# A change to a kernel

A Trainium2 kernel in Tile for eight cores. Each change is traced through the code before it is run; then its result is given, and at the end why.

## The inputs

From the reference program:

~~~python
kernel_name = 'mk_sandwich_d1_jaxref_r4_f94bd4'
~~~

The reference program's inputs, by name, type and shape, before any split over the cores:

~~~text
L0_attn_hidden_states: bfloat16 [4, 1024, 256]
L0_attn_Wq: bfloat16 [256, 256]
L0_attn_Wk: bfloat16 [256, 256]
L0_attn_Wv: bfloat16 [256, 256]
L0_attn_Wb: bfloat16 [4, 256]
L0_attn_conv_q: bfloat16 [256, 4]
L0_attn_conv_k: bfloat16 [256, 4]
L0_attn_conv_v: bfloat16 [256, 4]
L0_attn_fir_s: bfloat16 [4, 64, 3]
L0_attn_fir_m: bfloat16 [4, 64, 15]
L0_attn_fir_l: bfloat16 [4, 64, 63]
L0_attn_gate_w: bfloat16 [4, 5, 256]
L0_attn_gate_b: bfloat16 [4, 5]
L0_attn_log_temp: bfloat16 [4, 1]
L0_attn_eps_param: bfloat16 [4, 1]
L0_attn_norm_w: bfloat16 [64]
L0_attn_Wo: bfloat16 [256, 256]
L0_ffn_W_r: bfloat16 [256, 256]
L0_ffn_W_k: bfloat16 [256, 256]
L0_ffn_W_v: bfloat16 [256, 256]
L0_ffn_mu_r: bfloat16 [256]
L0_ffn_mu_k: bfloat16 [256]
~~~

## The kernel

This version passes the check below. Parts that the changes do not touch are left out, as marked.

~~~python
import ml_dtypes
import numpy as np
import concourse.bass as bass
from concourse import mybir
from concourse.kernels.custom_comms.operand import get_peer_info
from concourse.libnrt import PhysicalAddress, logical_to_physical_core_id
AF = mybir.ActivationFunctionType
OP = mybir.AluOpType
F32 = mybir.dt.float32
BF = mybir.dt.bfloat16
AX = mybir.AxisListType.X
def input_shard_spec():
    return {"L0_attn_hidden_states": (("core_a", "core_b"), None, None)}
def _consts():
    eye = np.eye(128, dtype=np.float32)
    r = np.arange(64)
    t2 = lambda m: np.tile(m.astype(np.float32), (2, 1))
    parts = {"ident": eye, "dmin": t2(np.where(np.eye(64) > 0, -1.0, 1e4)), "mu": t2(r[:, None] <= r[None, :])}
    for k in range(6):
        b = 2 ** k
        m = (r[:, None] // (2 * b) == r[None, :] // (2 * b)) & ((r[:, None] // b) % 2 == 1) & ((r[None, :] // b) % 2 == 0)
        if k == 0:
            parts["n0"] = t2(-(m + np.eye(64)))
            parts["n0t"] = t2(-(m.T + np.eye(64)))
        else:
            parts["m%d" % k] = t2(-(m + np.eye(64)))
    q = np.arange(128)
    same = q[:, None] // 64 == q[None, :] // 64
    parts["ma"] = (same & (q[:, None] <= q[None, :])).astype(np.float32)
    parts["ca"] = (q[:, None] <= q[None, :]).astype(np.float32)
    parts["mb"] = parts.pop("ma")
    parts["sel"] = np.stack([q < 64, q >= 64], 1) / 64.0
    z = np.zeros((128, 64))
    parts["s0"] = np.concatenate([z, t2(np.eye(64))], 1)
    off, cols, n = {}, [], 0
    for k, v in parts.items():
        off[k] = (n, v.shape[1])
        n += v.shape[1]
        cols.append(v)
    return np.concatenate(cols, 1).astype(ml_dtypes.bfloat16), off
def kernel(tc, ins, outs):
    nc = tc.nc
    I = {k.replace("L0_attn_", "").replace("L0_ffn_", "f_"): v for k, v in ins.items()}
    x, out = I["hidden_states"], outs[0]
    tab_np, coff = _consts()
    tab = nc.inline_tensor(tab_np, name="ctab")
    flag_np = np.zeros((2, 128, 1), np.float32)
    flag_np[1] = 1.0
    ftab = nc.inline_tensor(flag_np, name="ftab")
    NCOL = tab_np.shape[1]
    groups = [list(range(8))]
    with (
        tc.sbuf_pool(name="sb", bufs=1) as sb,
        tc.tile_pool(name="dr", bufs=1, space=bass.MemoryType.DRAM) as dr,
        tc.psum_pool(name="pp", bufs=1) as pp,
    ):
        def T(shape, dt=BF, name=None, tag=None, bufs=None):
            if tag:
                return sb.tile(shape, dt, name=name, tag=tag, bufs=bufs)
            return sb.tile(shape, dt, name=name)
        def PS(shape=(128, 512), dt=F32, tag="g", w=0):
            t = pp.tile(list(shape), dt, name=tag, tag=tag, bufs=4)
            n = int(np.prod(shape[1:]))
            for _ in range(w):
                P.matmul(t[:].rearrange("p a b -> p (a b)") if len(shape) == 3 else t[:], zz[:, 0:shape[0]], zz[:, 0:n], start=True, stop=True)
            return t
        V, S, G, P = nc.vector, nc.scalar, nc.gpsimd, nc.tensor
        cst = T([128, 4], F32, name="cst")
        for n, val in enumerate((1e-5, 1e-6, 1.0, 0.0)):
            V.memset(cst[:, n:n + 1], val)
        ct = T([128, NCOL], name="ct")
        xs = T([128, 4, 256], name="xs")
        xh = T([128, 256], name="xh")
        fl = T([128, 1], F32, name="fl")
        wq, wk, wv, wo, wr, wkf, wvf = (T([128, 2, 256], name="w%d" % n) for n in range(7))
        cv = T([128, 3, 2, 4], name="cv")
        def loadw(t, nm, eng):
            eng.dma_start(out=t[:], in_=I[nm][:].rearrange("(a p) d -> p a d", p=128))
        def loadcv(n, nm, eng):
            eng.dma_start(out=cv[:, n], in_=I[nm][:].rearrange("(a p) j -> p a j", p=128))
        pid = nc.sync.partition_id()
        pidv = nc.vector.partition_id()
        half = pid % 2
        nc.scalar.dma_start(out=ct[:, 0:128], in_=tab[:, 0:128])
        loadcv(1, "conv_k", nc.scalar)
        loadw(wk, "Wk", nc.scalar)
        nc.scalar.dma_start(out=xh[:], in_=x[0, 384:512])
        loadcv(2, "conv_v", nc.gpsimd)
        loadw(wv, "Wv", nc.gpsimd)
        loadcv(0, "conv_q", nc.gpsimd)
        loadw(wq, "Wq", nc.gpsimd)
        for k in range(2):
            nc.sync.dma_start(out=xs[:, 2 * k:2 * k + 2], in_=x[0, bass.ds(half * 512 + 256 * k, 256)].rearrange("(a p) d -> p a d", p=128))
        nc.sync.dma_start(out=fl[:], in_=ftab[bass.ds(half, 1)].rearrange("o p f -> (o p) f"))
        def C(k):
            o, n = coff[k]
            return ct[:, o:o + n]
        ident = C("ident")
        wg = T([24, 256], name="wg")
        nc.sync.dma_start(out=wg[0:20], in_=I["gate_w"].rearrange("h f d -> (h f) d"))
        nc.sync.dma_start(out=wg[20:24], in_=I["Wb"][:, :])
        prm = T([128, 32], name="prm")
        nc.sync.dma_start(out=prm[:, 0:20], in_=I["gate_b"].rearrange("h f -> (h f)").unsqueeze(0).to_broadcast([128, 20]))
        nc.sync.dma_start(out=prm[:, 20:24], in_=I["log_temp"].rearrange("h f -> (h f)").unsqueeze(0).to_broadcast([128, 4]))
        nc.sync.dma_start(out=prm[:, 24:28], in_=I["eps_param"].rearrange("h f -> (h f)").unsqueeze(0).to_broadcast([128, 4]))
        zz = T([128, 512], name="zz")
        V.memset(zz[:], 0.0)
        fpad = T([128, 2, 3, 93], name="fpad")
        V.memset(fpad[:], 0.0)
        for n, (nm, kk) in enumerate((("fir_s", 3), ("fir_m", 15), ("fir_l", 63))):
            nc.sync.dma_start(out=fpad[:, :, n, 78 - kk:78], in_=I[nm][:].rearrange("h v j -> (h v) j").rearrange("(a p) j -> p a j", p=128))
        nc.sync.dma_start(out=ct[:, 128:], in_=tab[:, 128:])
        for t, nm in ((wo, "Wo"), (wr, "f_W_r"), (wkf, "f_W_k"), (wvf, "f_W_v")):
            loadw(t, nm, nc.sync)
        mus = T([128, 2, 2], name="mus")
        nc.sync.dma_start(out=mus[:, 0], in_=I["f_mu_r"].rearrange("(a p) -> p a", p=128))
        nc.sync.dma_start(out=mus[:, 1], in_=I["f_mu_k"].rearrange("(a p) -> p a", p=128))
        nw = T([128, 1], name="nw")
        nc.sync.dma_start(out=nw[0:64], in_=I["norm_w"][:].unsqueeze(1))
        nc.sync.dma_start(out=nw[64:128], in_=I["norm_w"][:].unsqueeze(1))
        dum = T([128, 1], F32, name="dum")
        S.activation(dum[:], cst[:, 2:3], AF.Sqrt)
        def rsq(outt, var, **k):
            S.activation(outt, var, AF.Sqrt, bias=cst[:, 0:1], **k)
            V.reciprocal(outt, outt)
        E = mybir.EngineType
        rows = [slice(0, 64), slice(64, 128)]
        ub = lambda a, n=8: a.unsqueeze(1).to_broadcast([128, n, a.shape[1]])
        hd = lambda a: a.rearrange("p (h d) -> p h d", d=64)
        bc = lambda a: a.unsqueeze(2).to_broadcast([128, 4, 64])
        cvf = T([128, 3, 2, 4], F32, name="cvf")
        dg = T([128, 3, 2, 4, 128], name="dg")
# ... lines 133 to 137 left out
        WC = {1: T([128, 2, 4, 256], name="WC1")}
        PJ = {n: T([128, 2, 640], name="PJ%d" % n) for n in (0, 2)}
        WT = {n: T([128, 2, 256], name="WT%d" % n) for n in (0, 2)}
# ... lines 141 to 143 left out
        fD = dr.tile([93, 768], BF, name="fD")
# ... lines 145 to 147 left out
        pD = dr.tile([4, 512, 3], BF, name="pD")
# ... lines 149 to 156 left out
        vD = dr.tile([576, 256], BF, name="vD")
# ... lines 158 to 160 left out
        KV = T([128, 4, 2, 256], name="KV")
        KT = T([128, 2, 512], name="KT")
# ... lines 163 to 165 left out
        PV = T([128, 4, 256], name="PV")
        QT = T([128, 2, 512], name="QT")
# ... lines 168 to 174 left out
        DT = T([128, 8, 128], name="DT")
        for t in [DT] + XtE:
            V.memset(t[:], 0.0)
        HS = T([128, 8, 64], name="HS")
        nW = T([128, 4, 256], name="nW")
        U = T([128, 4, 256], name="U")
        RT = T([128, 2, 512], name="RT")
        RC = T([128, 2, 512], name="RC")
# ... lines 183 to 185 left out
        sin = T([128, 2, 64], name="sin")
        xt = lambda i: xh[:] if i == 0 else xs[:, i - 1]
        hcol = lambda hp, par: slice(128 * hp + 64 * par, 128 * hp + 64 * par + 64)
        def diag(n, c):
            for j in range(4):
                G.tensor_scalar(dg[:, n, c, j], ident, cvf[:, n, c, j:j + 1], None, op0=OP.mult)
        def foldw_mm(n, w, c, d):
            ps = PS((128, 4, 128), tag="f")
            P.matmul(ps[:], w[:, c, 128 * d:128 * d + 128], dg[:, n, c], start=True, stop=True)
            return ps
        def foldw_ev(n, c, d, ps, cp):
            cp(WC[n][:, d, :, 128 * c:128 * c + 128], ps[:])
        def conv(ps, n, c0, m):
            for j in range(4):
                for d in range(2):
                    P.matmul(ps[:], hT[:, d, c0 + j:c0 + j + m], WC[n][:, d, j], start=j + d == 0, stop=j + d == 4)
        def conv_k(i):
            ps = PS((128, 256))
            conv(ps, 1, 128 * (i + 1) - 3, 128)
            return ps
        vps = {}
        def proj(n, h0):
            for c in range(2):
                ps = vps["p", n, c] = PS(tag="f")
                for d in range(2):
                    P.matmul(ps[:], WT[n][:, d, 128 * c:128 * c + 128], hT[:, d, 128:640], start=d == 0, stop=d == 1)
            ps = vps["p", n, 2] = PS((128, 2, 128 - h0), tag="f")
            for c in range(2):
                for d in range(2):
                    P.matmul(ps[:, c], WT[n][:, d, 128 * c:128 * c + 128], hT[:, d, h0:128], start=d == 0, stop=d == 1)
        def proj_ev(n, c, cp, h0=0):
            if c < 2:
                cp(PJ[n][:, c, 128:640], vps["p", n, c][:])
            else:
                cp(PJ[n][:, :, h0:128], vps["p", n, 2][:])
        def tap(ps, n, c, t0, m):
            for j in range(4):
                P.matmul(ps, PJ[n][:, c, t0 + j:t0 + j + m], dg[:, n, c, j], start=j == 0, stop=j == 3)
        def conv2(n, k, c):
            if c == 0:
                vps["cv", n, k] = PS((128, 2, 256), tag="f")
            for a in range(2):
                tap(vps["cv", n, k][:, a, 128 * c:128 * c + 128], n, c, 128 * (2 * k + a + 1) - 3, 128)
        def conv_vh():
            vps["vh"] = PS((64, 256), tag="f")
            for c in range(2):
                tap(vps["vh"][:, 128 * c:128 * c + 128], 2, c, 61, 64)
        def silu_vh():
            S.activation(vh[:], vps["vh"][:], AF.Silu)
            nc.sync.dma_start(out=vD[0:64], in_=vh[:])
        def silu_v(k):
            S.activation(qkv[:, 2 * k:2 * k + 2, 512:768], vps["cv", 2, k][:], AF.Silu)
            nc.sync.dma_start(out=vD[64 + 256 * k:320 + 256 * k].rearrange("(a p) d -> p a d", p=128), in_=qkv[:, 2 * k:2 * k + 2, 512:768])
        def xw_load(k):
            nc.sync.dma_start(out=xw[0:78, 16 * k:16 * k + 16], in_=bass.AP(vD[:].tensor, vD[:].offset + 512 + 65536 * k, [[256, 78], [16 * 256, 16], [1, 256]]))
        def v_scaled(i):
            G.tensor_tensor(hd(KV[:, i, 1]), hd(qkv[:, i, 512:768]), bc(sc[:, i, 4:8]), OP.mult)
        def silu_q(k):
            S.activation(qkv[:, 2 * k:2 * k + 2, 0:256], vps["cv", 0, k][:], AF.Silu)
        def sq_q(i):
            G.tensor_tensor(sq[:, i, 0:256], qkv[:, i, 0:256], qkv[:, i, 0:256], OP.mult)
        def red_q(i):
            V.tensor_reduce(t12[:, i], hd(sq[:, i, 0:256]), axis=AX, op=OP.add)
        def fir(rr):
            ps = PS((128, 8, 48), tag="f")
            for ch in range(8):
                for h in range(4):
                    c = 64 * h + 8 * rr + ch
                    P.matmul(ps[32 * h:32 * h + 32, ch], xw[0:78, :, c], Tt[:, :, :, c], start=True, stop=True, tile_position=(0, 32 * h))
            vps["fir", rr] = ps
        def fir_ev(rr):
            V.tensor_tensor(z[:, :, :, 8 * rr:8 * rr + 8].rearrange("p f t c -> p c t f"), vps["fir", rr][:].rearrange("p c (t f) -> p c t f", f=3),
                            pg[:].unsqueeze(1).to_broadcast([128, 8, 16, 3]), OP.mult)
        def fir_ev2(rr):
            zr = T([128, 8, 48], name="zr%d" % rr, tag="zr", bufs=2)
            S.copy(zr[:], vps["fir", rr][:])
            G.tensor_tensor(z[:, :, :, 8 * rr:8 * rr + 8].rearrange("p f t c -> p c t f"), zr[:].rearrange("p c (t f) -> p c t f", f=3),
                            pg[:].unsqueeze(1).to_broadcast([128, 8, 16, 3]), OP.mult)
        def z_add(c0, c1, eng):
            for f in (1, 2):
                eng.tensor_tensor(z[:, 0, :, c0:c1], z[:, 0, :, c0:c1], z[:, f, :, c0:c1], OP.add)
        def wprep(n, w=None):
            w = w or (wo, wr, wkf, wvf)[n]
            ps = PS((128, 2, 256), BF, tag="f")
            for d in range(2):
                for c in range(2):
                    P.transpose(ps[:, d, 128 * c:128 * c + 128], w[:, c, 128 * d:128 * d + 128], ident)
            vps["w", n] = ps
        def wfin(n):
            ps = vps["w", n]
            if n == 0:
                for d in range(2):
                    S.activation(wof[:, d], ps[:, d], AF.Copy, scale=nwf[:, 0:1], accum_out=wom[:, d:d + 1])
                G.tensor_scalar(wom[:], wom[:], 1.0 / 256, None, op0=OP.mult)
                for d in range(2):
                    G.tensor_scalar(woT[:, d], wof[:, d], wom[:, d:d + 1], None, op0=OP.subtract)
            elif n == 3:
                S.activation(wvT[:], ps[:], AF.Copy, scale=0.5)
            else:
                if n == 2:
                    S.copy(wraw[:, n - 1], ps[:])
                for d in range(2):
                    for m in range(2):
                        G.tensor_scalar(FW[n - 1][m][:, d], wraw[:, n - 1, d], muf[:, m, n - 1, d:d + 1], None, op0=OP.mult)
        nwf = T([128, 1], F32, name="nwf")
        wof = T([128, 2, 256], F32, name="wof")
# ... lines 292 to 296 left out
        FW = [[T([128, 2, 256], name="fw%d%d" % (n, m)) for m in range(2)] for n in range(2)]
        Gr = T([128, 8, 64], name="Gr")
        with tc.manual_schedule(engines={E.PE, E.Activation, E.DVE, E.Pool}):
# ... lines 300 to 303 left out
            for j in range(4):
                V.tensor_scalar(dg[:, 1, 0, j], ident, cvf[:, 1, 0, j:j + 1], None, op0=OP.mult)
            for j in range(4):
                S.activation(dg[:, 1, 1, j], ident, AF.Copy, scale=cvf[:, 1, 1, j:j + 1])
            G.tensor_copy(cvf[:, 2], cv[:, 2])
            diag(2, 0)
# ... lines 310 to 313 left out
            fw = {(1, c, d): foldw_mm(1, wk, c, d) for c in range(2) for d in range(2)}
            V.bn_stats(st[:, 0], xt(0))
            V.bn_stats(st[:, 1], xt(1))
            V.bn_aggr(mv[:, 0], st[:, 0])
            V.bn_stats(st[:, 2], xt(2))
            V.bn_aggr(mv[:, 1], st[:, 1])
            V.bn_aggr(mv[:, 2], st[:, 2])
            foldw_ev(1, 0, 0, fw[1, 0, 0], S.copy)
            wprep(2, wv)
            S.activation(rs[:, 0:3], mv[:, 0:3, 1], AF.Sqrt, bias=cst[:, 0:1])
            foldw_ev(1, 0, 1, fw[1, 0, 1], S.copy)
            gps = PS((128, 2, 24), BF)
            for d in range(2):
                P.transpose(gps[:, d], wg[:, 128 * d:128 * d + 128], ident[:24, :24])
            V.bn_stats(st[:, 3], xt(3))
            V.reciprocal(rs[:, 0:3], rs[:, 0:3])
            V.bn_stats(st[:, 4], xt(4))
            V.tensor_tensor(rs[:, 0:1], rs[:, 0:1], fl[:], OP.mult)
            V.bn_aggr(mv[:, 3], st[:, 3])
            V.bn_aggr(mv[:, 4], st[:, 4])
            S.activation(rs[:, 3:5], mv[:, 3:5, 1], AF.Sqrt, bias=cst[:, 0:1])
            foldw_ev(1, 1, 0, fw[1, 1, 0], S.copy)
            hps = {}
            def hbT(i):
                V.tensor_scalar(hb[:, i], xt(i), mv[:, i, 0:1], rs[:, i:i + 1], op0=OP.subtract, op1=OP.mult)
                ps = hps[i] = PS((128, 2, 128), BF)
                for d in range(2):
                    P.transpose(ps[:, d], hb[:, i, 128 * d:128 * d + 128], ident)
            def hTc(i, cp):
                cp(hT[:, :, 128 * i:128 * i + 128], hps[i][:])
            hbT(1)
            hbT(0)
            V.reciprocal(rs[:, 3:5], rs[:, 3:5])
            hbT(2)
            hTc(1, S.copy)
# ... lines 349 to 358 left out
            def logits(i):
                for d in range(2):
                    P.matmul(lg[:, i], hT[:, d, 128 * (i + 1):128 * (i + 2)], wgT[:, d], start=d == 0, stop=d == 1)
            for i in range(4):
                logits(i)
            V.tensor_scalar(ep[:], prm[:, 24:28], 0.0, 0.2, op0=OP.max, op1=OP.min)
            S.activation(itmp[:], prm[:, 20:24], AF.Exp, scale=-1.0)
            kps = [conv_k(0)]
            V.tensor_scalar(e1[:], ep[:], -5.0, 1.0, op0=OP.mult, op1=OP.add)
            V.tensor_copy(lgs[:], lg[:])
            S.activation(kb[:, :, 4:8], lgs[:, :, 20:24], AF.Tanh, scale=0.5)
            S.copy(WT[2][:], vps["w", 2][:])
            b45 = lambda a: a.unsqueeze(1).to_broadcast([128, 4, 4]).unsqueeze(3).to_broadcast([128, 4, 4, 5])
            V.tensor_tensor(pr[:].rearrange("p a h f -> p a (h f)"), lgs[:, :, 0:20], prm[:, 0:20].unsqueeze(1).to_broadcast([128, 4, 20]), OP.add)
            V.tensor_tensor(pr[:], pr[:], b45(itmp[:]), OP.mult)
            V.tensor_reduce(red[:], pr[:], axis=AX, op=OP.max)
            V.tensor_tensor(pr[:], pr[:], red[:].unsqueeze(3).to_broadcast([128, 4, 4, 5]), OP.subtract)
            S.activation(pr[:], pr[:], AF.Exp)
            V.tensor_scalar(kb[:, :, 4:8], kb[:, :, 4:8], 0.5, 0.5, op0=OP.mult, op1=OP.add)
            kps.append(conv_k(1))
            kps.append(conv_k(2))
            V.tensor_copy(WT[0][:], vps["w", 0][:])
            kps.append(conv_k(3))
            def k_silu(i):
                S.activation(qkv[:, i, 256:512], kps[i][:], AF.Silu)
            def k_sq(i):
                V.tensor_tensor(sq[:, i, 256:512], qkv[:, i, 256:512], qkv[:, i, 256:512], OP.mult)
            def k_red(i):
                V.tensor_reduce(kb[:, i, 0:4], hd(sq[:, i, 256:512]), axis=AX, op=OP.add)
            k_silu(0)
            k_silu(1)
# ... lines 390 to 400 left out
            k_red(3)
            V.tensor_scalar(kb[:, :, 0:4], kb[:, :, 0:4], 1e-6, None, op0=OP.add)
            V.reciprocal(kb[:, :, 0:4], kb[:, :, 0:4])
            V.tensor_tensor(kb[:, :, 0:4], kb[:, :, 0:4], kb[:, :, 4:8], OP.mult)
            S.activation(sc[:], kb[:], AF.Sqrt)
            proj_ev(2, 2, S.copy, 61)
            conv2(2, 0, 0)
            conv2(2, 1, 0)
            for i in (2, 0, 1, 3):
                (G if i == 2 else V).tensor_tensor(hd(KV[:, i, 0]), hd(qkv[:, i, 256:512]), bc(sc[:, i, 0:4]), OP.mult)
            pss = None
            def kt(i):
                ps = PS((128, 2, 128), BF)
                for hp in range(2):
                    P.transpose(ps[:, hp], KV[:, i, 0, 128 * hp:128 * hp + 128], ident)
                (V.tensor_copy if i == 2 else S.copy)(KT[:, :, 128 * i:128 * i + 128], ps[:])
                if i == 3:
                    proj_ev(2, 1, S.copy)
            def gram(i):
                for par in range(2):
                    for hp in range(2):
                        for s in range(2):
                            kk = KT[rows[par], hp, 128 * i + 64 * s:128 * i + 64 * s + 64]
                            P.matmul(pss[par][rows[s], 2 * i + hp], kk, kk, start=True, stop=True)
# ... lines 425 to 431 left out
            conv_vh()
            ps = vps["fT"] = PS((93, 3, 256), BF, tag="f")
            for f in range(3):
                for c in range(2):
                    P.transpose(ps[:, f, 128 * c:128 * c + 128], fpad[:, c, f], ident)
            mbx = C("mb").rearrange("p (s c) -> p s c", s=2).unsqueeze(1).to_broadcast([128, 8, 2, 64])
            def gs_x(g):
                t = T([128, 8, 64], name="X%d" % g, tag="X%d" % g, bufs=2)
                V.tensor_tensor(t[:], Gs[g][:], ub(C("n0")), OP.mult)
                X.append(t)
                t = T([128, 8, 64], name="Xt%d" % g, tag="Xt%d" % g, bufs=2)
                G.tensor_tensor(t[:], Gs[g][:], ub(C("n0t")), OP.mult)
                Xt.append(t)
            def gs_l(g):
                V.tensor_tensor(LtE[g][:].rearrange("p e (s c) -> p e s c", s=2), Gs[g][:].unsqueeze(2).to_broadcast([128, 8, 2, 64]), mbx, OP.mult)
            X, Xt = [], []
            S.copy(Gr[:], pss[1][:])
# ... lines 449 to 464 left out
            def softmax_rest():
                V.tensor_reduce(red[:], pr[:], axis=AX, op=OP.add)
                V.reciprocal(red[:], red[:])
                V.tensor_tensor(red[:], red[:], e1[:].unsqueeze(1).to_broadcast([128, 4, 4]), OP.mult)
                V.tensor_tensor(pr[:], pr[:], red[:].unsqueeze(3).to_broadcast([128, 4, 4, 5]), OP.mult)
                V.tensor_tensor(pr[:], pr[:], b45(ep[:]), OP.add)
                V.tensor_copy(prb[:], pr[:, :, :, 0:3])
                for i in range(4):
                    nc.sync.dma_start(out=pD[:, 128 * i:128 * i + 128].rearrange("h p f -> p h f"), in_=prb[:, i])
                nc.sync.dma_start(out=pg[:], in_=pD[:].rearrange("h (b t) f -> (h b) t f", t=16))
            def prod(out, l, r, ss=(0, 1)):
                for e in range(8):
                    for s in ss:
                        P.matmul(out[rows[s], e], l[rows[s], e], r[rows[s], e], start=True, stop=True)
            def fill1():
                proj(0, 125)
            def fill1a():
                proj_ev(0, 0, V.tensor_copy)
                proj_ev(0, 2, S.copy, 125)
            def fill1b():
                proj_ev(0, 1, S.copy)
                for i in range(4):
                    v_scaled(i)
            def fill2():
                conv2(0, 0, 0)
                conv2(0, 0, 1)
                wprep(0)
            def fill2a():
                V.tensor_copy(nwf[:], nw[:])
                V.tensor_copy(muf[:, 0], mus[:])
                V.tensor_scalar(muf[:, 1], mus[:], -1.0, 1.0, op0=OP.mult, op1=OP.add)
                softmax_rest()
                silu_q(0)
            def fill2b():
                sq_q(0)
                sq_q(1)
            def fill3():
                conv2(0, 1, 0)
                conv2(0, 1, 1)
                for g in range(2):
                    ps = PS((64, 8, 64), tag="f")
                    for i in range(4):
                        for hp in range(2):
                            P.matmul(ps[:, 2 * i + hp], KT[rows[g], hp, 128 * i:128 * i + 64], KT[rows[g], hp, 128 * i + 64:128 * i + 128], start=True, stop=True)
                    vps["c", g] = ps
            def fill3a():
                red_q(0)
                red_q(1)
                silu_q(1)
                sq_q(2)
                sq_q(3)
            def fill3b():
                wfin(0)
                S.copy(LT21[0][:], vps["c", 0][:])
                for i in range(4):
                    G.tensor_tensor(hd(PV[:, i]), hd(qkv[:, i, 512:768]), bc(pr[:, i, :, 4]), OP.mult)
            def fill4():
                wprep(1)
            def fill4a():
                red_q(2)
                red_q(3)
                V.tensor_scalar(t12[:], t12[:], 1e-6, None, op0=OP.add)
                V.reciprocal(t12[:], t12[:])
            def fill4b():
                V.tensor_copy(LT21[1][:], vps["c", 1][:])
                S.activation(scq[:], t12[:], AF.Sqrt)
                S.copy(wraw[:, 0], vps["w", 1][:])
            def fill5():
                fir(0)
                fir(1)
            def fill5a():
                V.tensor_tensor(scq[:], scq[:], pr[:, :, :, 3], OP.mult)
                for i in range(4):
                    G.tensor_tensor(hd(Qs[:, i]), hd(qkv[:, i, 0:256]), bc(scq[:, i]), OP.mult)
                wfin(1)
            nop = lambda: None
            fill = [None, (fill1, fill1a, fill1b), (fill2, fill2a, fill2b), (fill3, fill3a, fill3b), (fill4, fill4a, fill4b), (fill5, fill5a, nop)]
            for k in range(1, 6):
                R, rp = [], []
# ... lines 544 to 567 left out
            def m_xh(g):
                ps = PS((64, 8, 64))
                prod(ps, Xt[g], R[g], ss=(0,))
                S.copy(Xh[g][:], ps[:])
            def m_xt(g):
                ps = PS((128, 8, 64))
                prod(ps, R[g], Xt[g])
                Tc(XtE[g][rows[1], :, 64:128], ps[rows[1]])
                Tc(XtE[g][rows[0], :, 0:64], ps[rows[0]])
            def m_r21(g):
                ps = PS((128, 8, 64))
                for e in range(8):
                    P.matmul(ps[rows[1], e], LT21[g][:, e], Xh[g][:, e], start=True, stop=True)
                S.activation(R21[g][rows[1]], ps[rows[1]], AF.Copy, scale=-1.0)
            def m_t21(g):
                ps = PS((64, 8, 64))
                for e in range(8):
                    P.matmul(ps[:, e], R21[g][rows[1], e], XtE[g][rows[1], e, 64:128], start=True, stop=True)
                S.copy(XtE[g][rows[0], :, 64:128], ps[:])
# ... lines 587 to 595 left out
            fir_ev(0)
            def qt(i, cp):
                ps = PS((128, 2, 128), BF, tag="f")
                for hp in range(2):
                    P.transpose(ps[:, hp], Qs[:, i, 128 * hp:128 * hp + 128], ident)
                cp(QT[:, :, 128 * i:128 * i + 128], ps[:])
            v4 = lambda t, g, par: t[:, 2 * g:2 * g + 2].rearrange("p i (h e d) -> p i h e d", h=2, e=2)[:, :, :, par]
            for par in range(2):
                for g in range(2):
# ... lines 605 to 609 left out
                    if par:
                        V.tensor_scalar(v4(nW, g, par), pv[:, :, :, 0], -1.0, None, op0=OP.mult)
                    else:
                        S.activation(v4(nW, g, par), pv[:, :, :, 0], AF.Copy, scale=-1.0)
                    cpy[par](v4(U, g, par), pv[:, :, :, 1])
            qt(0, S.copy)
# ... lines 616 to 633 left out
            for hp in range(2):
                V.tensor_copy(sst[:, 0, hp], C("s0"))
                ps = PS((128, 128))
                P.matmul(ps[:], ident, C("s0"), start=True, stop=False, skip_group_check=True)
                psS.append(ps)
            def scan(c):
                for hp in range(2):
                    u = 2 * c + hp
                    P.matmul(psS[hp][:], DT[:, u], sst[:, c, hp, :], start=False, stop=False, skip_group_check=True)
                    P.matmul(psS[hp][:, 0:64], ident, HS[:, u], start=False, stop=True, skip_group_check=True)
                    (S.copy if hp else V.tensor_copy)(sst[:, c + 1, hp], psS[hp][:])
            scan(0)
# ... lines 646 to 653 left out
            V.tensor_copy(sf[:], sst[:, 4, :, 0:64])
            with tc.collective(replica_groups=groups, shared_outs=[sall[:]], sems=1) as cc:
                (recv,) = cc.sems
                inc = cc.remote_dma_broadcast_einops(sall[:], sf[:].rearrange("p a b -> p (a b)"), remote_sem=recv, repeat="R p f -> S p R f")
                cc.wait_inc(recv, inc, acquire=[sall[:]])
            AT = [T([128, 8, 128], name="AT%d" % par) for par in range(2)]
            def at(par, g):
                q0 = 64 * par
                ps = PS((128, 4, 128))
                for u in range(4):
                    i, hp = 2 * g + u // 2, u % 2
                    P.matmul(ps[:, u], KT[q0:q0 + 64, hp, 128 * i:128 * i + 128], QT[q0:q0 + 64, hp, 128 * i:128 * i + 128], start=True, stop=True)
                V.tensor_tensor(AT[par][:, 4 * g:4 * g + 4], ps[:], ub(C("ca"), 4), OP.mult)
# ... lines 667 to 679 left out
            for hp in range(2):
                ps = PS((128, 4, 128))
                for i in range(4):
                    for par in range(2):
                        P.matmul(ps[rows[par], i], nW[:, i, hcol(hp, par)], AT[par][:, 2 * i + hp], start=True, stop=True)
                V.tensor_tensor(RT[:, hp], ps[:].rearrange("p a b -> p (a b)"), QT[:, hp], OP.add)
            fir(7)
            fir_ev(6)
# ... lines 688 to 693 left out
            for hp in range(2):
                P.matmul(oT[hp][:], ident, zz[:], start=True, stop=False, skip_group_check=True)
                for i in range(4):
                    cs = slice(128 * i, 128 * i + 128)
                    for par in range(2):
                        P.matmul(oT[hp][rows[par], cs], U[:, i, hcol(hp, par)], AT[par][:, 2 * i + hp], **kw)
            for hp in range(2):
                ps = PS((128, 4, 128))
                for i in range(4):
                    for par in range(2):
                        q = rows[par]
                        P.matmul(ps[q, i], sst[q, i, hp, 64:128], RT[q, hp, 128 * i:128 * i + 128], start=True, stop=True)
                S.copy(RC[:, hp], ps[:].rearrange("p a b -> p (a b)"))
                for i in range(4):
                    for par in range(2):
                        q = rows[par]
                        P.matmul(oT[hp][q, 128 * i:128 * i + 128], sst[q, i, hp, 0:64], RT[q, hp, 128 * i:128 * i + 128], **kw)
            for hp in range(2):
                for i in range(4):
                    P.matmul(oT[hp][:, 128 * i:128 * i + 128], PV[:, i, 128 * hp:128 * hp + 128], ident, **kw)
            for t in range(16):
                for h in range(4):
                    hp, par = h // 2, h % 2
                    ov = oT[hp][rows[par]].rearrange("p (b t) -> p t b", t=16)
                    P.matmul(ov[:, t], z[32 * h:32 * h + 32, 0, t], ident[32 * h:32 * h + 32, 32 * h:32 * h + 32], tile_position=(32 * h, 64 * par), **kw)
            every = T([128, 2, 8, 512], name="every", tag="big", bufs=1)
            G.memset(every[:], 0.0)
            prev = (pidv // 2) * 2
            V.tensor_scalar(sin[:].rearrange("p a b -> p (a b)"), sall[:, bass.ds(prev, 1), :].rearrange("p o f -> p (o f)"), fl[:, 0:1], None, op0=OP.mult)
        oq = T([128, 2, 512], name="oq")
        rmf = T([128, 4, 4], F32, name="rmf")
        rmb = T([128, 4, 4], name="rmb")
        rB = T([128, 2, 512], name="rB")
        on = T([128, 2, 512], name="on")
        x1 = T([128, 4, 256], F32, name="x1")
        h2 = T([128, 4, 256], name="h2")
        h2T = T([128, 2, 513], name="h2T")
        jk = T([128, 256], name="jk")
        rs2 = T([128, 4], F32, name="rs2")
        st3 = T([128, 4, 6], F32, name="st3")
        mv3 = T([128, 4, 2], F32, name="mv3")
        rs3 = T([128, 4], F32, name="rs3")
        hall = T([128, 8, 2], name="hall")
        hl = T([128, 2], name="hl")
        kaT = T([128, 2, 512], name="kaT")
        kr = T([128, 2, 512], name="kr")
        th = T([128, 4, 256], F32, name="th")
        y3 = T([128, 4, 256], F32, name="y3")
        st4 = T([128, 4, 6], F32, name="st4")
        mv4 = T([128, 4, 2], F32, name="mv4")
        rs4 = T([128, 4], F32, name="rs4")
        nb4 = T([128, 4], F32, name="nb4")
        ob = T([128, 1024], name="ob")
        pidg = nc.gpsimd.partition_id()
        prevg = (pidg // 2) * 2
        with tc.manual_schedule(engines={E.PE, E.Activation, E.DVE}):
            cs = lambda hf: slice(256 * hf, 256 * hf + 256)
            tl = lambda hf: slice(2 * hf, 2 * hf + 2)
            pair = lambda hf: (2 * hf + 1, 2 * hf)
            for hf in (1, 0):
                for hp in range(2):
                    for par in range(2):
                        P.matmul(oT[hp][rows[par], cs(hf)], sin[rows[par], hp], RC[rows[par], hp, cs(hf)], start=False, stop=True, skip_group_check=True)
            rms = {}
            def ms(hf):
                for hp in range(2):
                    S.activation(oq[:, hp, cs(hf)], oT[hp][:, cs(hf)], AF.Square)
                ps = rms[hf] = PS((128, 2, 4))
                for hp in range(2):
                    for i in range(2):
                        t0 = 256 * hf + 128 * i
                        P.matmul(ps[:, i, 2 * hp:2 * hp + 2], oq[:, hp, t0:t0 + 128], C("sel"), start=True, stop=True)
            def rb(hf):
                rsq(rmf[:, tl(hf)], rms[hf][:])
                V.tensor_copy(rmb[:, tl(hf)], rmf[:, tl(hf)])
                for hp in range(2):
                    ps = rms[hf, hp] = PS((128, 2, 128))
                    for i in range(2):
                        for par in range(2):
                            h = 2 * hp + par
                            P.matmul(ps[rows[par], i], rmb[:, 2 * hf + i, h:h + 1].to_broadcast([128, 64]), ident, start=True, stop=True)
            def onorm(hf):
                for hp in range(2):
                    S.copy(rB[:, hp, cs(hf)], rms[hf, hp][:].rearrange("p a b -> p (a b)"))
                    V.tensor_tensor(on[:, hp, cs(hf)], oT[hp][:, cs(hf)], rB[:, hp, cs(hf)], OP.mult)
            wops = {}
            def wo_mm(hf):
                for i in pair(hf):
                    ps = wops[i] = PS((128, 256))
                    for hp in range(2):
                        P.matmul(ps[:], on[:, hp, 128 * i:128 * i + 128], woT[:, hp], start=hp == 0, stop=hp == 1)
            def wo_var(hf):
                for i in pair(hf):
                    S.activation(jk[:], wops[i][:], AF.Square, accum_out=rs2[:, i:i + 1])
                rsq(rs2[:, tl(hf)], rs2[:, tl(hf)], scale=1.0 / 256)
            def res(hf):
                for i in pair(hf):
                    V.scalar_tensor_tensor(x1[:, i], wops[i][:], rs2[:, i:i + 1], xs[:, i], op0=OP.mult, op1=OP.add)
                    V.bn_stats(st3[:, i], x1[:, i])
                for i in pair(hf):
                    V.bn_aggr(mv3[:, i], st3[:, i])
            def ln2(hf):
                rsq(rs3[:, tl(hf)], mv3[:, tl(hf), 1])
            def h2n(hf):
                for i in pair(hf):
                    V.tensor_scalar(h2[:, i], x1[:, i], mv3[:, i, 0:1], rs3[:, i:i + 1], op0=OP.subtract, op1=OP.mult)
                    ps = PS((128, 2, 128), BF)
                    for d in range(2):
                        P.transpose(ps[:, d], h2[:, i, 128 * d:128 * d + 128], ident)
                    S.copy(h2T[:, :, 1 + 128 * i:129 + 128 * i], ps[:])
                    if i == 3:
                        G.tensor_copy(hl[:], h2T[:, :, 512])
            def warm(n):
                ps = PS(tag="f")
                for _ in range(n):
                    P.matmul(ps[:], zz[:, 0:128], zz[:], start=True, stop=True)
            def k_mm(hf):
                t0 = 256 * hf
                for c in range(2):
                    ps = PS((128, 256))
                    n = 0
                    for (wt, lo) in ((FW[1][0], 1), (FW[1][1], 0)):
                        for d in range(2):
                            P.matmul(ps[:], wt[:, d, 128 * c:128 * c + 128], h2T[:, d, t0 + lo:t0 + lo + 256], start=n == 0, stop=n == 3)
                            n += 1
                    S.activation(kr[:, c, cs(hf)], ps[:], AF.Relu)
                    V.tensor_tensor(kaT[:, c, cs(hf)], kr[:, c, cs(hf)], kr[:, c, cs(hf)], OP.mult)
            def r_mm(hf):
                for i in pair(hf):
                    ps = PS((128, 256), tag="f")
                    n = 0
                    for (wt, lo) in ((FW[0][0], 1), (FW[0][1], 0)):
                        for d in range(2):
                            P.matmul(ps[:], h2T[:, d, 128 * i + lo:128 * i + lo + 128], wt[:, d], start=n == 0, stop=n == 3)
                            n += 1
                    S.activation(th[:, i], ps[:], AF.Tanh, scale=0.5)
            def kv_mm(hf):
                for i in pair(hf):
                    ps = PS((128, 256))
                    for c in range(2):
                        P.matmul(ps[:], kaT[:, c, 128 * i:128 * i + 128], wvT[:, c], start=c == 0, stop=c == 1)
                    V.scalar_tensor_tensor(y3[:, i], th[:, i], 1.0, ps[:], op0=OP.add, op1=OP.mult)
                    V.bn_stats(st4[:, i], y3[:, i])
                for i in pair(hf):
                    V.bn_aggr(mv4[:, i], st4[:, i])
            def ln3(hf):
                rsq(rs4[:, tl(hf)], mv4[:, tl(hf), 1])
                V.scalar_tensor_tensor(nb4[:, tl(hf)], mv4[:, tl(hf), 0], -1.0, rs4[:, tl(hf)], op0=OP.mult, op1=OP.mult)
            def fin(hf):
                for i in pair(hf):
                    S.activation(y3[:, i], y3[:, i], AF.Identity, scale=rs4[:, i:i + 1], bias=nb4[:, i:i + 1])
                for i in pair(hf):
                    V.tensor_tensor(ob[:, 256 * i:256 * i + 256], y3[:, i], x1[:, i], OP.add)
            ms(1)
            rb(1)
            ms(0)
            onorm(1)
            rb(0)
            wo_mm(1)
            wo_var(1)
            onorm(0)
            res(1)
            wo_mm(0)
            wo_var(0)
            ln2(1)
            warm(2)
            h2n(1)
            res(0)
            warm(6)
            ln2(0)
            h2n(0)
            S.activation(dum[:], rs3[:, 0:1], AF.Tanh)
            with tc.collective(replica_groups=groups, shared_outs=[hall[:]], sems=1) as cc:
                (recv,) = cc.sems
                inc = cc.remote_dma_broadcast_einops(hall[:], hl[:], remote_sem=recv, repeat="R p f -> S p R f")
                cc.wait_inc(recv, inc, acquire=[hall[:]])
            G.tensor_scalar(h2T[:, :, 0], hall[:, bass.ds(prevg, 1), :].rearrange("p o f -> p (o f)"), fl[:, 0:1], None, op0=OP.mult)
            k_mm(1)
            r_mm(1)
            kv_mm(1)
            k_mm(0)
            r_mm(0)
            S.activation(dum[:], th[:, 0, 0:1], AF.Sqrt, scale=0.0, bias=cst[:, 2:3])
            ln3(1)
            kv_mm(0)
            fin(1)
            ln3(0)
            fin(0)
        of = out[:, :, :].rearrange("b (h a p) d -> p (b h) a d", h=2, p=128)
        with tc.collective(replica_groups=groups, shared_outs=[every[:]], sems=2) as cc:
            recv = cc.sems
            for arm in tc.SwitchCoreId([E.Pool], n=256):
                rank = arm.logical % 8
                pas = [PhysicalAddress.from_phys(logical_to_physical_core_id(arm.logical - rank + r, arm.node_id_4), node_id=arm.node_id_4) for r in range(8)]
                if rank:
                    to = get_peer_info(pas[rank], pas[0])
                    for hf in (1, 0):
                        cc.remote_dma(every[:, hf, rank], ob[:, 512 * hf:512 * hf + 512], remote_sem=recv[hf], pid=to.peer_pid, routing_id=to.peer_routing_id, dma_engine_mask=to.peer_dma_mask)
                else:
                    cc.wait_entry_barrier(synchronizes=[every[:]])
                    tot = sum(bin(get_peer_info(pas[r], pas[0]).peer_dma_mask).count("1") for r in range(1, 8))
                    for hf in (1, 0):
                        cc.wait_inc(recv[hf], tot, acquire=[every[:, hf]])
        for hf in (1, 0):
            for r in range(8):
                src = ob[:, 512 * hf:512 * hf + 512] if r == 0 else every[:, hf, r]
                (nc.sync if r % 2 else nc.scalar).dma_start(out=of[:, r, 2 * hf:2 * hf + 2], in_=src.rearrange("p (a d) -> p a d", a=2))
~~~

## The check

Each version is built for the chip and then run in the instruction-level simulator with its race detector on. The run must end, and the outputs must be finite and agree with the reference within bounds. A version can fail by a data race, a semaphore race, a deadlock, NaN or inf, wrong values, a read of memory that it has not written, or a refusal by the build. The simulator fills memory that was never written with NaN and refuses most reads of bytes that still belong to an earlier tile. Tile gives a tile its slot at its first write; tiles of one tag take their slots in the order in which the code first writes them, while other ready work may be reordered; a deadlock over slots is found when the kernel is built. The race detector takes semaphore waits and drains, with what follows from them, as order. Queue order serves between TensorE's matmuls and transposes, except in the row-tile case below; on another engine it does not order a compute instruction's write after an earlier compute instruction's read, whatever the distance. It also counts as data races, when nothing orders them, two engines on one PSUM bank and 32-partition quadrant, reads included; two matmuls from different row tiles of one tiling mode into one bank and quadrant; and two Pool instructions in which different Q7 cores both read or both write the same 16 partitions, the cores being counted from each operand's start partition. A wait on an engine's compute instruction covers its earlier compute instructions. Most reads of SBUF or PSUM bytes last written under another tensor's name are refused, padding included.

## Change 1, to the kernel above

~~~diff
--- before.py
+++ after.py
@@ -65,8 +65,8 @@
                 P.matmul(t[:].rearrange("p a b -> p (a b)") if len(shape) == 3 else t[:], zz[:, 0:shape[0]], zz[:, 0:n], start=True, stop=True)
             return t
         V, S, G, P = nc.vector, nc.scalar, nc.gpsimd, nc.tensor
-        cst = T([128, 4], F32, name="cst")
-        for n, val in enumerate((1e-5, 1e-6, 1.0, 0.0)):
+        cst = T([128, 5], F32, name="cst")
+        for n, val in enumerate((1e-5, 1e-6, 1.0, 0.0, -0.5)):
             V.memset(cst[:, n:n + 1], val)
         ct = T([128, NCOL], name="ct")
         xs = T([128, 4, 256], name="xs")
@@ -754,18 +754,21 @@
                 for hp in range(2):
                     for par in range(2):
                         P.matmul(oT[hp][rows[par], cs(hf)], sin[rows[par], hp], RC[rows[par], hp, cs(hf)], start=False, stop=True, skip_group_check=True)
-            rms = {}
-            def ms(hf):
+            rms, wops, ht, yps = {}, {}, {}, {}
+            def sqr(hf):
                 for hp in range(2):
                     S.activation(oq[:, hp, cs(hf)], oT[hp][:, cs(hf)], AF.Square)
+            def ms(hf):
                 ps = rms[hf] = PS((128, 2, 4))
                 for hp in range(2):
                     for i in range(2):
                         t0 = 256 * hf + 128 * i
                         P.matmul(ps[:, i, 2 * hp:2 * hp + 2], oq[:, hp, t0:t0 + 128], C("sel"), start=True, stop=True)
+            def rt(hf):
+                S.activation(rmf[:, tl(hf)], rms[hf][:], AF.Sqrt, bias=cst[:, 0:1])
+                with nc.allow_low_precision(reason="broadcast through the PE in bf16"):
+                    V.reciprocal(rmb[:, tl(hf)], rmf[:, tl(hf)])
             def rb(hf):
-                rsq(rmf[:, tl(hf)], rms[hf][:])
-                V.tensor_copy(rmb[:, tl(hf)], rmf[:, tl(hf)])
                 for hp in range(2):
                     ps = rms[hf, hp] = PS((128, 2, 128))
                     for i in range(2):
@@ -776,7 +779,6 @@
                 for hp in range(2):
                     S.copy(rB[:, hp, cs(hf)], rms[hf, hp][:].rearrange("p a b -> p (a b)"))
                     V.tensor_tensor(on[:, hp, cs(hf)], oT[hp][:, cs(hf)], rB[:, hp, cs(hf)], OP.mult)
-            wops = {}
             def wo_mm(hf):
                 for i in pair(hf):
                     ps = wops[i] = PS((128, 256))
@@ -785,24 +787,23 @@
             def wo_var(hf):
                 for i in pair(hf):
                     S.activation(jk[:], wops[i][:], AF.Square, accum_out=rs2[:, i:i + 1])
-                rsq(rs2[:, tl(hf)], rs2[:, tl(hf)], scale=1.0 / 256)
-            def res(hf):
-                for i in pair(hf):
-                    V.scalar_tensor_tensor(x1[:, i], wops[i][:], rs2[:, i:i + 1], xs[:, i], op0=OP.mult, op1=OP.add)
-                    V.bn_stats(st3[:, i], x1[:, i])
-                for i in pair(hf):
-                    V.bn_aggr(mv3[:, i], st3[:, i])
-            def ln2(hf):
-                rsq(rs3[:, tl(hf)], mv3[:, tl(hf), 1])
-            def h2n(hf):
-                for i in pair(hf):
-                    V.tensor_scalar(h2[:, i], x1[:, i], mv3[:, i, 0:1], rs3[:, i:i + 1], op0=OP.subtract, op1=OP.mult)
-                    ps = PS((128, 2, 128), BF)
-                    for d in range(2):
-                        P.transpose(ps[:, d], h2[:, i, 128 * d:128 * d + 128], ident)
-                    S.copy(h2T[:, :, 1 + 128 * i:129 + 128 * i], ps[:])
-                    if i == 3:
-                        G.tensor_copy(hl[:], h2T[:, :, 512])
+                S.activation(rs2[:, tl(hf)], rs2[:, tl(hf)], AF.Sqrt, bias=cst[:, 0:1], scale=1.0 / 256)
+            def res(i):
+                V.scalar_tensor_tensor(x1[:, i], wops[i][:], rs2[:, i:i + 1], xs[:, i], op0=OP.mult, op1=OP.add)
+                V.bn_stats(st3[:, i], x1[:, i])
+            def agg(i, j):
+                for a in range(i, j):
+                    V.bn_aggr(mv3[:, a], st3[:, a])
+                S.activation(rs3[:, i:j], mv3[:, i:j, 1], AF.Sqrt, bias=cst[:, 0:1])
+            def h2n(i):
+                V.tensor_scalar(h2[:, i], x1[:, i], mv3[:, i, 0:1], rs3[:, i:i + 1], op0=OP.subtract, op1=OP.mult)
+            def h2t(i, cp):
+                ps = PS((128, 2, 128), BF)
+                for d in range(2):
+                    P.transpose(ps[:, d], h2[:, i, 128 * d:128 * d + 128], ident)
+                cp(h2T[:, :, 1 + 128 * i:129 + 128 * i], ps[:])
+                if i == 3:
+                    G.tensor_copy(hl[:], h2T[:, :, 512])
             def warm(n):
                 ps = PS(tag="f")
                 for _ in range(n):
@@ -810,73 +811,101 @@
             def k_mm(hf):
                 t0 = 256 * hf
                 for c in range(2):
-                    ps = PS((128, 256))
+                    ps = yps["k", hf, c] = PS((128, 256))
                     n = 0
                     for (wt, lo) in ((FW[1][0], 1), (FW[1][1], 0)):
                         for d in range(2):
                             P.matmul(ps[:], wt[:, d, 128 * c:128 * c + 128], h2T[:, d, t0 + lo:t0 + lo + 256], start=n == 0, stop=n == 3)
                             n += 1
-                    S.activation(kr[:, c, cs(hf)], ps[:], AF.Relu)
+            def k_act(hf):
+                for c in range(2):
+                    S.activation(kr[:, c, cs(hf)], yps["k", hf, c][:], AF.Relu)
                     V.tensor_tensor(kaT[:, c, cs(hf)], kr[:, c, cs(hf)], kr[:, c, cs(hf)], OP.mult)
             def r_mm(hf):
                 for i in pair(hf):
-                    ps = PS((128, 256), tag="f")
+                    ps = yps["r", i] = PS((128, 256), tag="f")
                     n = 0
                     for (wt, lo) in ((FW[0][0], 1), (FW[0][1], 0)):
                         for d in range(2):
                             P.matmul(ps[:], h2T[:, d, 128 * i + lo:128 * i + lo + 128], wt[:, d], start=n == 0, stop=n == 3)
                             n += 1
-                    S.activation(th[:, i], ps[:], AF.Tanh, scale=0.5)
+            def r_act(hf):
+                for i in pair(hf):
+                    S.activation(th[:, i], yps["r", i][:], AF.Tanh, scale=0.5)
             def kv_mm(hf):
                 for i in pair(hf):
-                    ps = PS((128, 256))
+                    ps = yps["v", i] = PS((128, 256))
                     for c in range(2):
                         P.matmul(ps[:], kaT[:, c, 128 * i:128 * i + 128], wvT[:, c], start=c == 0, stop=c == 1)
-                    V.scalar_tensor_tensor(y3[:, i], th[:, i], 1.0, ps[:], op0=OP.add, op1=OP.mult)
+            def y_st(hf):
+                for i in pair(hf):
+                    V.scalar_tensor_tensor(y3[:, i], th[:, i], 1.0, yps["v", i][:], op0=OP.add, op1=OP.mult)
                     V.bn_stats(st4[:, i], y3[:, i])
                 for i in pair(hf):
                     V.bn_aggr(mv4[:, i], st4[:, i])
+                V.tensor_scalar(nb4[:, tl(hf)], mv4[:, tl(hf), 1], 1e-5, None, op0=OP.add)
             def ln3(hf):
-                rsq(rs4[:, tl(hf)], mv4[:, tl(hf), 1])
-                V.scalar_tensor_tensor(nb4[:, tl(hf)], mv4[:, tl(hf), 0], -1.0, rs4[:, tl(hf)], op0=OP.mult, op1=OP.mult)
+                G.tensor_tensor(rs4[:, tl(hf)], nb4[:, tl(hf)], cst[:, 4:5].to_broadcast([128, 2]), OP.pow)
+                for i in pair(hf):
+                    V.tensor_scalar(y3[:, i], y3[:, i], mv4[:, i, 0:1], None, op0=OP.subtract)
             def fin(hf):
                 for i in pair(hf):
-                    S.activation(y3[:, i], y3[:, i], AF.Identity, scale=rs4[:, i:i + 1], bias=nb4[:, i:i + 1])
-                for i in pair(hf):
-                    V.tensor_tensor(ob[:, 256 * i:256 * i + 256], y3[:, i], x1[:, i], OP.add)
+                    V.scalar_tensor_tensor(ob[:, 256 * i:256 * i + 256], y3[:, i], rs4[:, i:i + 1], x1[:, i], op0=OP.mult, op1=OP.add)
+            sqr(1)
             ms(1)
+            sqr(0)
+            rt(1)
             rb(1)
             ms(0)
             onorm(1)
+            rt(0)
+            wo_mm(1)
             rb(0)
-            wo_mm(1)
             wo_var(1)
             onorm(0)
-            res(1)
+            V.reciprocal(rs2[:, 2:4], rs2[:, 2:4])
+            res(3)
             wo_mm(0)
             wo_var(0)
-            ln2(1)
-            warm(2)
+            res(2)
+            agg(2, 4)
+            V.reciprocal(rs2[:, 0:2], rs2[:, 0:2])
+            res(1)
+            V.reciprocal(rs3[:, 2:4], rs3[:, 2:4])
+            agg(1, 2)
+            h2n(3)
+            h2n(2)
+            V.reciprocal(rs3[:, 1:2], rs3[:, 1:2])
             h2n(1)
-            res(0)
-            warm(6)
-            ln2(0)
-            h2n(0)
-            S.activation(dum[:], rs3[:, 0:1], AF.Tanh)
+            warm(4)
+            h2t(3, S.copy)
+            h2t(2, S.copy)
             with tc.collective(replica_groups=groups, shared_outs=[hall[:]], sems=1) as cc:
                 (recv,) = cc.sems
                 inc = cc.remote_dma_broadcast_einops(hall[:], hl[:], remote_sem=recv, repeat="R p f -> S p R f")
                 cc.wait_inc(recv, inc, acquire=[hall[:]])
             G.tensor_scalar(h2T[:, :, 0], hall[:, bass.ds(prevg, 1), :].rearrange("p o f -> p (o f)"), fl[:, 0:1], None, op0=OP.mult)
+            res(0)
+            agg(0, 1)
+            h2t(1, S.copy)
+            V.reciprocal(rs3[:, 0:1], rs3[:, 0:1])
+            h2n(0)
+            S.activation(dum[:], rs3[:, 0:1], AF.Tanh)
             k_mm(1)
+            k_act(1)
+            h2t(0, S.copy)
             r_mm(1)
+            r_act(1)
             kv_mm(1)
+            y_st(1)
             k_mm(0)
             r_mm(0)
-            S.activation(dum[:], th[:, 0, 0:1], AF.Sqrt, scale=0.0, bias=cst[:, 2:3])
             ln3(1)
+            fin(1)
+            k_act(0)
+            r_act(0)
             kv_mm(0)
-            fin(1)
+            y_st(0)
             ln3(0)
             fin(0)
         of = out[:, :, :].rearrange("b (h a p) d -> p (b h) a d", h=2, p=128)
~~~

### Trace

1. Hunks in diff order.
 - `cst` becomes `[128, 5]` with -0.5 in column 4.
 - `ms` splits into `sqr` (ACT, `oq`), `ms` (PE, tag "g"), and `rt` (ACT Sqrt into `rmf`, DVE reciprocal into bf16 `rmb`). `rb` keeps only its matmuls.
 - `wops` moves up; the dictionary `yps` is new and `ht` is unused.
 - `wo_var` loses its reciprocal. `res` is per tile, `agg` takes `bn_aggr` and Sqrt, `h2n` and `h2t` are split.
 - `k_mm`, `r_mm` and `kv_mm` lose their readers to `k_act`, `r_act` and `y_st`.
 - `ln3` uses Pool `OP.pow` and a DVE subtraction; `fin` becomes one DVE instruction.
 - The call order changes, and some calls move past the `hall` collective.

2. Column 4 of `cst`. The loop `V.memset(cst[:, n:n + 1], val)` now has five trips, n = 0..4, and the last writes -0.5 into column 4. It stands at the top of the kernel, before any reader. Growth is 4 bytes per partition.

3. `rt` and `rb`. `rms[hf]` is `[128, 2, 4]`, as is `rmf[:, tl(hf)]`; for hf = 1 that is rows 2..3. Sqrt with bias `cst[:, 0:1]` is what `rsq` did. The reciprocal goes to bf16 directly, inside `nc.allow_low_precision(reason=...)`, instead of fp32 followed by a copy. Does a bf16 destination lose anything? VectorE computes in fp32 internally, so one rounding happens in both versions. `rb` reads `rmb`, which `rt(1)` and `rt(0)` write before `rb(1)` and `rb(0)` respectively.

4. PSUM reads of `oT`. Could ACT in `sqr(0)` share a bank with DVE in `onorm(1)`? ACT order is sqr(1), sqr(0), Sqrt of rt(1), then the `rB` copies. `V.tensor_tensor(on..., oT[hp]..., rB...)` waits for the `rB` copy. The Trainium skill states that ScalarE's queue is strict FIFO, and a wait on that copy covers sqr(0). For `onorm(0)` both Squares are earlier still. PE writes both halves of `oT` before sqr(1), and no PE write to it follows.

5. Slots of tag "g", four banks s1..s4, in code order. ms(1) s1; rb(1) s2, s3; ms(0) s4. wo_mm(1): `wops[3]` takes s1, free after rt(1)'s Sqrt; `wops[2]` takes s2, free after onorm(1)'s first copy. rb(0) takes s3 and s4, free after onorm(1)'s second copy and rt(0)'s Sqrt. All those readers precede in code.
 wo_mm(0) is the suspicious place, since `res(2)` comes after it and still reads `wops[2]`. Can `wops[0]` wait for ever? rb(0)'s two banks are freed by the copies of onorm(0), which stand before wo_mm(0), so two banks can be had. If s1 and s2 were chosen instead, PE would wait for res(3) and res(2). DVE reaches res(2) right after res(3), needing only `rs2[:, 2:4]` from wo_var(1), already issued on ACT. No edge runs from res(2) back to wo_mm(0), so no cycle under either choice.

6. Later "g" tiles. h2t(3) and h2t(2) need banks while `wops[0]` may be live; res(3), res(2) and res(1) have released three. h2t(1) follows res(0). k_mm(1) takes two, read by k_act(1); h2t(0) takes one; kv_mm(1) two, read by y_st(1); k_mm(0) two. At k_mm(0) the greatest live set is v3, v2 and its own pair, four. kv_mm(0) then waits for y_st(1) on DVE and k_act(0) on ACT, both before it in code. Tag "f": warm has one tile without a reader, r_mm(1) two, and r_mm(0) two with r_act(1) earlier. The line that allocates `oT` is left out; its last read is in onorm(0), ahead of all of these.

7. Engine-order cycles. PE: ms(1), rb(1), ms(0), wo_mm(1), rb(0), wo_mm(0), warm, h2t(3), h2t(2), h2t(1), k_mm(1), h2t(0), r_mm(1), kv_mm(1), k_mm(0), r_mm(0), kv_mm(0). rb(0) waits for DVE's reciprocal in rt(0), which follows onorm(1) on DVE; that needs only rb(1). ACT in wo_var(0) waits for wo_mm(0), whose `on` comes from onorm(0). h2t(0) on PE waits for h2n(0), which follows the res(0) chain and nothing from k_act. Every dependency points backwards in code.

8. Reciprocals in place. `rs2[:, 2:4]` is square-rooted in wo_var(1), inverted before res(3) and res(2). `rs2[:, 0:2]` is inverted after wo_var(0), before res(1) and res(0). `agg(2, 4)` fills `rs3[:, 2:4]`, `agg(1, 2)` column 1, `agg(0, 1)` column 0; each is inverted once before its `h2n`. `mv3[:, a]` comes from `st3[:, a]`, written by `res(a)` earlier: 3 and 2, then 1, then 0. No column is missed or inverted twice.

9. Columns of `h2T`. Tile i lands in 1+128i to 128+128i. k_mm(1) with lo = 0 reads 256..511; column 256 is the last of tile 1, so h2t(1) must precede it, and it does. r_mm(1) for i = 2 also begins at 256. k_mm(0) reads 0..255; column 0 comes from the Pool instruction after the collective, and columns 1..128 from h2t(0), both earlier in code. `hl` copies column 512 after h2t(3), before the broadcast. The moved ACT copies touch columns 1..256, distinct from column 0; a coarser dependency would only delay them, since the collective needs h2t(3) alone.

10. The `pow`. `nb4` holds variance + 1e-5, written by DVE in y_st. Pool reads `nb4[:, tl(hf)]` as `[128, 2]` and `cst[:, 4:5].to_broadcast([128, 2])`, both fp32 in SBUF, and writes `rs4`. No PSUM operand is involved, and the base is positive, so no NaN arises. Whether the Pool accepts `OP.pow` in a tensor-tensor instruction is a real question: the Trainium skill does not say. GPSIMD runs software on its cores and nothing printed excludes the operation; this stays a residual risk.

11. `ln3` and `fin`. DVE subtracts `mv4[:, i, 0:1]` from `y3` in place, same element by element; statistics were taken before. `fin` gives y3·rs4 + x1, algebraically the old scale and bias result. `rs4` passes from Pool to DVE through a tile, so its wait is generated. `ob[:, 256 * i:...]` is written for i = 3, 2, 1, 0, all 1024 columns, before the final DMAs.

12. PSUM readers elsewhere. DVE's `res` and ACT's `wo_var` read the same `wops` banks, but `res` needs `rs2` from the Sqrt that follows both Squares. In y_st only DVE reads `yps["v", i]`, and only ACT reads the k and r banks. The second `dum` activation is dropped; it fed nothing.

13. Weighing. Slots, orders, columns and values close. The riskiest new access is the read of `rs4` written by Pool `pow`, closed by `G.tensor_tensor(rs4[:, tl(hf)], nb4[:, tl(hf)], ...)` standing before `fin` on tracked tiles. The remaining doubt is a build refusal over `pow`. A pass is forecast.

Verdict before the run: it passes the check (chance of passing: 82 in 100).

### Result

The version passed the check.

## Why change 1 passed

A near version read memory that it had not written, or went out of bounds:

~~~text
concourse.bass_interp.WorkerFailure: Worker process crashed during simulation: 1 (exit code 1), 2 (exit code 1), 3 (exit code 1), 4 (exit code 1), 5 (exit code 1), 6 (exit code 1), 7 (exit code 1), 8 (exit code 1)
Worker 1 raised RuntimeError: Attempt to read data for sbuf tensor h2T_1785 (id: 137) accessed memory that's partially uninitialized
(The other workers' errors are in this exception's `raised`, and on stderr.)
~~~

From that version to this one (the hunks that bear on the fault; one other is left out):

~~~diff
--- before.py
+++ after.py
@@ -869,27 +863,22 @@
             rb(0)
             wo_var(1)
-            res(1)
             onorm(0)
+            V.reciprocal(rs2[:, 2:4], rs2[:, 2:4])
+            res(3)
             wo_mm(0)
             wo_var(0)
-            ln2(1)
+            res(2)
+            agg(2, 4)
+            V.reciprocal(rs2[:, 0:2], rs2[:, 0:2])
+            res(1)
+            V.reciprocal(rs3[:, 2:4], rs3[:, 2:4])
+            agg(1, 2)
+            h2n(3)
+            h2n(2)
+            V.reciprocal(rs3[:, 1:2], rs3[:, 1:2])
             h2n(1)
-            warm(3)
-            h2t(1)
-            res(0)
-            h2c(1)
-            ln2(0)
-            k_mm(1)
-            S.activation(dum[:], rs3[:, 0:1], AF.Tanh)
-            h2n(0)
-            k_act(1)
-            r_mm(1)
-            h2t(0)
-            r_act(1)
-            h2c(0)
-            kv_mm(1)
-            y_st(1)
-            k_mm(0)
-            r_mm(0)
+            warm(4)
+            h2t(3, S.copy)
+            h2t(2, S.copy)
             with tc.collective(replica_groups=groups, shared_outs=[hall[:]], sems=1) as cc:
                 (recv,) = cc.sems
@@ -897,4 +886,19 @@
                 cc.wait_inc(recv, inc, acquire=[hall[:]])
             G.tensor_scalar(h2T[:, :, 0], hall[:, bass.ds(prevg, 1), :].rearrange("p o f -> p (o f)"), fl[:, 0:1], None, op0=OP.mult)
+            res(0)
+            agg(0, 1)
+            h2t(1, S.copy)
+            V.reciprocal(rs3[:, 0:1], rs3[:, 0:1])
+            h2n(0)
+            S.activation(dum[:], rs3[:, 0:1], AF.Tanh)
+            k_mm(1)
+            k_act(1)
+            h2t(0, S.copy)
+            r_mm(1)
+            r_act(1)
+            kv_mm(1)
+            y_st(1)
+            k_mm(0)
+            r_mm(0)
             ln3(1)
             fin(1)
~~~

The easiest break is the boundary column of `h2T`. `k_mm(1)` has t0 = 256, and its lo = 0 term reads columns 256..511. `S.copy`-style writes put tile i in columns 1+128i..128+128i, so column 256 belongs to tile 1, not to tiles 2 or 3. `h2t(1, S.copy)` stands before `k_mm(1)` and writes 129..256. Column 0, read by `k_mm(0)`, comes from `G.tensor_scalar(h2T[:, :, 0], ...)`, which now also stands earlier.

The near version called `k_mm(1)` and `r_mm(1)` after `h2c(1)`. The body of `h2c` is not printed; by `pair(1)` it serves tiles 3 and 2, so only columns 257..512. `h2c(0)`, the writer of column 256, came later. It also called `k_mm(0)` and `r_mm(0)` before the collective and the column 0 write.

The deciding rule comes from the code and the check: dependencies follow code order, so a read coded before its writer gets no wait on it, and a matmul's read of unwritten memory is refused. The message names only `h2T` as "partially uninitialized". The first such read is likely column 256 in `k_mm(1)`; column 0 is a second, behind it. A version with only one of the two repaired was not run.

On a chip. No chip run of this version is shown, and a pass in the simulator leaves that open.

The trace in hindsight. The forecast was right. Step 9 decided it: column 256 is the last of tile 1, so `h2t(1)` must precede `k_mm(1)`, and column 0 is written before `k_mm(0)`. One statement there is false: "k_mm(0) reads 0..255". That is the lo = 0 term; the lo = 1 term reads 1..256, so 0..256 in all. Columns 129..256 come from `h2t(1)`, also earlier, so the finding stands. Step 1 is also wrong that `rt` was split from `ms`: its Sqrt and reciprocal stood in `rb`, and only `sqr` came out of `ms`. Nothing in the forecast rested on that. The pass settles for the build and simulator step 10's doubt over `OP.pow` on Pool and the slot choice left open in step 5. Step 6 touched the left-out allocation of `oT`.

To carry over. When calls that fill and read one tile by halves are reordered, list each read's columns for every offset, here lo = 0 and lo = 1, and check that the neighbour tile's boundary column is written earlier in the code.
